# Pool-queue indirect DMAs of the first phase: how many edge-matrix scatters are in flight, and one set of completion semaphores shared by the scatters and the later edge-feature row fetches

A Trainium2 kernel in raw Bass, reviewed for correctness before it was run.

## The reference

~~~python
import numpy as np
import jax
import jax.numpy as jnp
def _softmax(x, axis=-1):
    return jax.nn.softmax(x, axis=axis)
def _gelu(x):
    return jax.nn.gelu(x, approximate=True)
def _silu(x):
    return jax.nn.silu(x)
def _sigmoid(x):
    return jax.nn.sigmoid(x)
def _layernorm(x, axis=-1, eps=1e-05):
    m = jnp.mean(x, axis=axis, keepdims=True)
    v = jnp.var(x, axis=axis, keepdims=True)
    return (x - m) / jnp.sqrt(v + eps)
def _scatter_add(tgt, idx, src, axis=0):
    return tgt.at[idx].add(src)
def _segment_sum(src, seg, n):
    return jax.ops.segment_sum(src, seg, n)
kernel_name = 'mk_gnn_preln_d4_gnn_r16_bba598'
def setup_inputs(seed: int=0):
    np.random.seed(seed)
    _w = jnp.asarray
    def _rec_inputs():
        import jax
        import jax.numpy as jnp
        _gk = jax.random.key(seed)
        x = -0.0005121 + 1.001 * jax.random.normal(jax.random.fold_in(_gk, 1), (6250, 64), jnp.float32)
        src = jax.random.randint(jax.random.fold_in(_gk, 2), (200000,), 0, 6250, jnp.int32)
        dst = jnp.minimum((6250 * jax.random.uniform(jax.random.fold_in(_gk, 3), (200000,)) ** 2.0).astype(jnp.int32), 99999)
        _o = jnp.argsort(dst, stable=True)
        src = src[_o]
        dst = dst[_o]
        edge_attr_32 = -5.16925e-05 + 1.00005 * jax.random.normal(jax.random.fold_in(_gk, 13), (200000, 32), jnp.float32)
        edge_type_4 = jax.random.randint(jax.random.fold_in(_gk, 15), (200000,), 0, 4, jnp.int32)
        return (x, src, dst, edge_attr_32, edge_type_4)
    x, src, dst, edge_attr_32, edge_type_4 = _rec_inputs()
    def _L0_gnn_setup():
        import jax, jax.numpy as jnp
        import numpy as np
        N = 3125
        E = 50000
        H = 64
        K = 4
        STEPS = 4
        def _gru_cell(a, feat, w_ih, w_hh, b_ih, b_hh):
            gi = a @ w_ih.T + b_ih
            gh = feat @ w_hh.T + b_hh
            i_r, i_z, i_n = jnp.split(gi, 3, axis=-1)
            h_r, h_z, h_n = jnp.split(gh, 3, axis=-1)
            r = jax.nn.sigmoid(i_r + h_r)
            z = jax.nn.sigmoid(i_z + h_z)
            n = jnp.tanh(i_n + r * h_n)
            return (1.0 - z) * n + z * feat
        key = jax.random.key(seed)
        ks = jax.random.split(key, 10)
        s = 0.05
        return {'h': jax.random.normal(ks[0], (N, H), jnp.float32), 'W': jax.random.normal(ks[1], (K, H, H), jnp.float32) * s, 'b': jax.random.normal(ks[2], (K, H), jnp.float32) * s, 'w_ih': jax.random.normal(ks[3], (3 * H, H), jnp.float32) * s, 'w_hh': jax.random.normal(ks[4], (3 * H, H), jnp.float32) * s, 'b_ih': jax.random.normal(ks[5], (3 * H,), jnp.float32) * s, 'b_hh': jax.random.normal(ks[6], (3 * H,), jnp.float32) * s, 'src': jax.random.randint(ks[7], (E,), 0, N, dtype=jnp.int32), 'dst': jax.random.randint(ks[8], (E,), 0, N, dtype=jnp.int32), 'etypes': jax.random.randint(ks[9], (E,), 0, K, dtype=jnp.int32)}
    _L0_gnn_all = _L0_gnn_setup()
    _L0_gnn_in = {k: v for k, v in _L0_gnn_all.items() if k in ('W', 'b', 'w_ih', 'w_hh', 'b_ih', 'b_hh')}
    del _L0_gnn_all
    def _L1_gnn_setup():
        import jax, jax.numpy as jnp
        import numpy as np
        N_NODES = 3125
        N_EDGES = 50000
        IN_DIM = 64
        OUT_DIM = 64
        ALPHA = 0.2
        key = jax.random.key(seed)
        k1, k2, k3, k4 = jax.random.split(key, 4)
        x = jax.random.normal(k1, (N_NODES, IN_DIM), dtype=jnp.float32)
        edge_index = jax.random.randint(k2, (2, N_EDGES), 0, N_NODES, dtype=jnp.int64)
        W = jax.random.normal(k3, (OUT_DIM, IN_DIM), dtype=jnp.float32) * (1.0 / np.sqrt(IN_DIM))
        a = jax.random.normal(k4, (1, 2 * OUT_DIM), dtype=jnp.float32) * (1.0 / np.sqrt(2 * OUT_DIM))
        return {'x': x, 'edge_index': edge_index, 'W': W, 'a': a}
    _L1_gnn_all = _L1_gnn_setup()
    _L1_gnn_in = {k: v for k, v in _L1_gnn_all.items() if k in ('W', 'a')}
    del _L1_gnn_all
    def _L2_gnn_setup():
        import jax, jax.numpy as jnp
        import numpy as np
        N_SRC = 6250
        N_DST = 6250
        N_EDGES = 62500
        D = 64
        key = jax.random.key(seed)
        k1, k2, k3 = jax.random.split(key, 3)
        src_emb = jax.random.normal(k1, (N_SRC, D), dtype=jnp.float32)
        edge_src = jax.random.randint(k2, (N_EDGES,), 0, N_SRC, dtype=jnp.int64)
        edge_dst = jax.random.randint(k3, (N_EDGES,), 0, N_DST, dtype=jnp.int64)
        return {'src_emb': src_emb, 'edge_src': edge_src, 'edge_dst': edge_dst, 'num_dst': N_DST}
    _L2_gnn_all = _L2_gnn_setup()
    _L2_gnn_in = {k: v for k, v in _L2_gnn_all.items() if k in ()}
    del _L2_gnn_all
    def _L3_gnn_setup():
        import jax, jax.numpy as jnp
        import numpy as np
        N_NODES = 6250
        N_EDGES = 200000
        EDGE_OUT = 32
        HID = 128
        NODE_OUT = 64
        N_GRAPHS = 16
        key = jax.random.key(seed)
        ks = jax.random.split(key, 9)
        x = jax.random.normal(ks[0], (N_NODES, 64), dtype=jnp.float32)
        edge_index = jax.random.randint(ks[1], (2, N_EDGES), 0, N_NODES, dtype=jnp.int64)
        edge_attr = jax.random.normal(ks[2], (N_EDGES, EDGE_OUT), dtype=jnp.float32)
        u = jax.random.normal(ks[3], (N_GRAPHS, 1), dtype=jnp.float32)
        batch = jnp.sort(jax.random.randint(ks[4], (N_NODES,), 0, N_GRAPHS, dtype=jnp.int64))
        d_in = 3 * EDGE_OUT + 1
        W1 = jax.random.normal(ks[5], (d_in, HID), dtype=jnp.float32) / np.sqrt(d_in)
        b1 = jnp.zeros((HID,), dtype=jnp.float32)
        W2 = jax.random.normal(ks[6], (HID, NODE_OUT), dtype=jnp.float32) / np.sqrt(HID)
        b2 = jnp.zeros((NODE_OUT,), dtype=jnp.float32)
        return {'x': x, 'edge_index': edge_index, 'edge_attr': edge_attr, 'u': u, 'batch': batch, 'W1': W1, 'b1': b1, 'W2': W2, 'b2': b2}
    _L3_gnn_all = _L3_gnn_setup()
    _L3_gnn_in = {k: v for k, v in _L3_gnn_all.items() if k in ('u', 'W1', 'b1', 'W2', 'b2')}
    del _L3_gnn_all
    return {'x': x, 'src': src, 'dst': dst, 'edge_attr_32': edge_attr_32, 'edge_type_4': edge_type_4, 'L0_gnn_W': _L0_gnn_in['W'], 'L0_gnn_b': _L0_gnn_in['b'], 'L0_gnn_w_ih': _L0_gnn_in['w_ih'], 'L0_gnn_w_hh': _L0_gnn_in['w_hh'], 'L0_gnn_b_ih': _L0_gnn_in['b_ih'], 'L0_gnn_b_hh': _L0_gnn_in['b_hh'], 'L1_gnn_W': _L1_gnn_in['W'], 'L1_gnn_a': _L1_gnn_in['a'], 'L3_gnn_u': _L3_gnn_in['u'], 'L3_gnn_W1': _L3_gnn_in['W1'], 'L3_gnn_b1': _L3_gnn_in['b1'], 'L3_gnn_W2': _L3_gnn_in['W2'], 'L3_gnn_b2': _L3_gnn_in['b2']}
def reference(x, src, dst, edge_attr_32, edge_type_4, L0_gnn_W, L0_gnn_b, L0_gnn_w_ih, L0_gnn_w_hh, L0_gnn_b_ih, L0_gnn_b_hh, L1_gnn_W, L1_gnn_a, L3_gnn_u, L3_gnn_W1, L3_gnn_b1, L3_gnn_W2, L3_gnn_b2):
    import jax
    import jax.numpy as jnp
    def _L0_gnn_ref(h, W, b, w_ih, w_hh, b_ih, b_hh, src, dst, etypes):
        import jax, jax.numpy as jnp
        import numpy as np
        N = 3125
        E = 50000
        H = 64
        K = 4
        STEPS = 4
        def _gru_cell(a, feat, w_ih, w_hh, b_ih, b_hh):
            gi = a @ w_ih.T + b_ih
            gh = feat @ w_hh.T + b_hh
            i_r, i_z, i_n = jnp.split(gi, 3, axis=-1)
            h_r, h_z, h_n = jnp.split(gh, 3, axis=-1)
            r = jax.nn.sigmoid(i_r + h_r)
            z = jax.nn.sigmoid(i_z + h_z)
            n = jnp.tanh(i_n + r * h_n)
            return (1.0 - z) * n + z * feat
        num_nodes = h.shape[0]
        def step(feat, _):
            transformed = jnp.einsum('nd,khd->knh', feat, W) + b[:, None, :]
            msgs = transformed[etypes, src]
            a = jax.ops.segment_sum(msgs, dst, num_segments=num_nodes)
            feat = _gru_cell(a, feat, w_ih, w_hh, b_ih, b_hh)
            return (feat, None)
        feat, _ = jax.lax.scan(step, h, None, length=STEPS)
        return feat
    def _L1_gnn_ref(x, edge_index, W, a):
        import jax, jax.numpy as jnp
        import numpy as np
        N_NODES = 3125
        N_EDGES = 50000
        IN_DIM = 64
        OUT_DIM = 64
        ALPHA = 0.2
        num_nodes = x.shape[0]
        h = x @ W.T
        src, dst = (edge_index[0], edge_index[1])
        a_src = a[0, :OUT_DIM]
        a_dst = a[0, OUT_DIM:]
        e = jax.nn.leaky_relu(h[src] @ a_src + h[dst] @ a_dst, ALPHA)
        seg_max = jax.ops.segment_max(e, src, num_segments=num_nodes)
        exp_e = jnp.exp(e - seg_max[src])
        denom = jax.ops.segment_sum(exp_e, src, num_segments=num_nodes)
        attention = exp_e / denom[src]
        h_prime = jax.ops.segment_sum(attention[:, None] * h[src], dst, num_segments=num_nodes)
        return jax.nn.elu(h_prime)
    def _L2_gnn_ref(src_emb, edge_src, edge_dst, num_dst):
        import jax, jax.numpy as jnp
        import numpy as np
        N_SRC = 6250
        N_DST = 6250
        N_EDGES = 62500
        D = 64
        messages = src_emb[edge_src]
        dst_emb = jax.ops.segment_sum(messages, edge_dst, num_segments=num_dst)
        return dst_emb
    def _L3_gnn_ref(x, edge_index, edge_attr, u, batch, W1, b1, W2, b2):
        import jax, jax.numpy as jnp
        import numpy as np
        N_NODES = 6250
        N_EDGES = 200000
        EDGE_OUT = 32
        HID = 128
        NODE_OUT = 64
        N_GRAPHS = 16
        N = x.shape[0]
        row = edge_index[0]
        seg_sum = jax.ops.segment_sum(edge_attr, row, num_segments=N)
        seg_max = jax.ops.segment_max(edge_attr, row, num_segments=N)
        cnt = jax.ops.segment_sum(jnp.ones((edge_attr.shape[0], 1), edge_attr.dtype), row, num_segments=N)
        seg_mean = seg_sum / jnp.maximum(cnt, 1.0)
        seg_max = jnp.where(cnt > 0, seg_max, 0.0)
        h = jnp.concatenate([seg_sum, seg_max, seg_mean, u[batch]], axis=1)
        h = jax.nn.relu(h @ W1 + b1)
        return h @ W2 + b2
    edge_index = jnp.stack([src, dst])
    batch0 = jnp.zeros((6250,), jnp.int32)
    h = jnp.maximum(_layernorm(x, axis=-1), 0.0)
    x = x + _L0_gnn_ref(h, L0_gnn_W, L0_gnn_b, L0_gnn_w_ih, L0_gnn_w_hh, L0_gnn_b_ih, L0_gnn_b_hh, src, dst, edge_type_4)
    h = jnp.maximum(_layernorm(x, axis=-1), 0.0)
    x = x + _L1_gnn_ref(h, edge_index, L1_gnn_W, L1_gnn_a)
    h = jnp.maximum(_layernorm(x, axis=-1), 0.0)
    x = x + _L2_gnn_ref(h, src, dst, 6250)
    h = jnp.maximum(_layernorm(x, axis=-1), 0.0)
    x = x + _L3_gnn_ref(h, edge_index, edge_attr_32, L3_gnn_u, batch0, L3_gnn_W1, L3_gnn_b1, L3_gnn_W2, L3_gnn_b2)
    return x
_drawn_inputs = setup_inputs
def setup_inputs(seed=0):
    import zlib
    import numpy as np
    out = dict(_drawn_inputs(seed))
    spreads = {'L3_gnn_b1': (0.0, 2.0), 'L3_gnn_b2': (0.0, 2.0)}
    factors = {'L0_gnn_b_hh': 2.818, 'L1_gnn_a': 6.761, 'L3_gnn_u': 30.158}
    for name, (base, spread) in spreads.items():
        noise = np.random.default_rng([zlib.crc32(name.encode()), seed]).standard_normal(out[name].shape)
        drawn = base * np.exp(spread * noise) if base else spread * noise
        out[name] = jnp.asarray(drawn.astype(out[name].dtype))
    for name, factor in factors.items():
        out[name] = (out[name] * factor).astype(out[name].dtype)
    return out
~~~

## The kernel before

This version passed the check below.

Parts that the change does not touch are left out, as marked.

~~~python
import concourse.bass as bass
from concourse import mybir
from contextlib import ExitStack
from itertools import count
F32 = mybir.dt.float32
BF16 = mybir.dt.bfloat16
F16 = mybir.dt.float16
F32R = mybir.dt.float32r
I32 = mybir.dt.int32
U16 = mybir.dt.uint16
U8 = mybir.dt.uint8
ALU = mybir.AluOpType
ACT = mybir.ActivationFunctionType
AX = mybir.AxisListType
P = 128
N = 6250
NB = 49
NP = NB * P
D = 64
FA = 32
KT = 4
STEPS = 4
E = 200000
EC = 1568
ET = P * EC
HID = 128
BIG = 3.4028234663852886e38
PAD = 1e38
LP, LC = 125, 1600
SW = 2048
NCOL = (E + P - 1) // P
GC = 16
NGC = (NCOL + GC - 1) // GC
COLS = KT * NP
CB = COLS // 512
SIZE_BITS = 18
TRASH = -(-NP * COLS >> SIZE_BITS) << SIZE_BITS
MARK = 1 << 29
ALL = TRASH + P * SW
LEVELS = 18
ROUNDS = 2 * (LEVELS - 11)
OFF = 1024
HQ = NP // 2
GW = 448
NG = HQ // GW
SEG = 256
NSG = SW // SEG
LIVE = -(-E // SW)
NX = -(-LIVE * NSG // P)
XR = NX * P
APART = 64
XALL = XR * NP + P * NSG * APART
UNIT = 2.0 ** 24
PPS = KT * NB + NX
SLAB = 49
NS = EC // SLAB
LATE = 45
EXTRA_GROUP = 42
EXTRA_BLOCK = 42
LOT = 7
NL = NB // LOT
HALF = 25 * P
SPEC = 24
FIRST = 25
FETCHES = 6
AFLOAT = 4
QW = 1568
NQ = NP // QW
assert NCOL % GC > AFLOAT or NCOL % GC == 0
assert LP * LC == E and LC <= SW and COLS % 512 == 0 and NP * COLS <= TRASH and ALL < MARK
assert NS * SLAB == EC and HQ == NG * GW and NQ * QW == NP and SPEC * P + D == HQ and KT < NX <= 2 * KT
def pieces(c):
    return KT if c <= NB else NX - KT
def walk():
    return [*range(NB - 4), NB, NB + 1, *range(NB - 4, NB)]
def first_pieces():
    found, n = {}, 0
    for c in walk():
        found[c] = n
        n += pieces(c)
    return found
FIRST_OF = first_pieces()
def piece_no(c, k):
    return FIRST_OF[c] + k
def widened_by():
    found, done = [], {"act": 0, "dve": 0}
    for n in range(PPS):
        both = n >= FIRST_OF[NB - 1] or FIRST_OF[NB] <= n < FIRST_OF[NB] + NX
        who = "dve" if both and n % 2 == 0 else "act"
        done[who] += 1
        found.append((who, done[who]))
    return found
WIDENED = widened_by()
RAWS, WIDES, TBUFS, DIRECT = 4, 5, 4, 4
BLOCKS = 2 * NB
def half_pieces():
    found, units = [], []
    for st in range(1, STEPS):
        for h in range(2):
# ... lines 100 to 106 left out
PIECES, HALF_LOADS = half_pieces()
MPS = len(PIECES) // (STEPS - 1)
HALF_AT = MPS // 2
LEAD = WIDES - 1
assert MPS == 2 * (NB * KT + NX)
def by_dve(m):
    return m % 5 in (1, 3)
# ... lines 114 to 127 left out
def products_at():
    found, p = {}, 2
    for c in range(NB):
        for k in ((0, 2) if c % 3 == 0 else (1,)):
            if p < NB:
                found[c, k] = p
                p += 1
    assert p == NB
    return found
PRODUCTS = products_at()
MADE = {KT * c + k + 1: p for (c, k), p in PRODUCTS.items()}
SENT = {0: (0,), 1: (1,)}
for at, p in MADE.items():
    SENT[at + 2] = SENT.get(at + 2, ()) + (p,)
EXTRA_TICK = HALF_AT - 8
LUMP = 4
LUMPS = 2 * FA // LUMP
SLABS = 3
SLAB_US, STEP_US, TICK_US, LATE_US = 78, 850, 1.97, 13
# ... lines 147 to 157 left out
SCANS, STORES = slab_turns()
assert len(SCANS) == NS * LUMPS and max(STORES) < MPS * (STEPS - 1)
GATHERED = {(6, 0): 1, (16, 15): 2, (27, 0): 3}
def node_rows(tile, rows):
# ... lines 162 to 172 left out
def in_turn(js):
    body, tail = js[:-2], js[-2:]
    return [(h, j) for j in body for h in range(2)] + [(h, j) for h in range(2) for j in tail]
def handed_over():
    n, at, cur, found = 0, [0, 0], [0, 0], []
    def run(order):
        nonlocal n
        for h, _ in order:
            n += 1
            at[h], cur[h] = n, 1 - cur[h]
    def both():
        nonlocal n
        n += 1
        for h in range(2):
            at[h], cur[h] = n, 1 - cur[h]
    for k in range(1, 11):
        run([(h, j) for j in range(k) for h in range(2)])
    both()
    both()
    run(in_turn([9, 8, 7, 6, 5, 4, 3, 2, 1, 0]))
    for k in range(12, LEVELS + 1):
        found.append([(at[h], cur[h]) for h in range(2)])
        run([(h, j) for j in range(k - 11) for h in range(2)])
        both()
        run(in_turn([9, 8, 7]))
        found.append([(at[h], cur[h]) for h in range(2)])
        run(in_turn([6, 5, 4, 3, 2, 1, 0]))
    assert cur[0] == cur[1]
    return found, n, cur[0]
TURNS, COMPARED, LAST = handed_over()
def build(nc, x, src, dst, attr, etype, W0, b0, wih, whh, bih, bhh, W1g, a1, u3, W13, b13, W23, b23, out):
    top = ExitStack()
    class Phase(ExitStack):
        stale = []
        def __init__(self):
            super().__init__()
            self.held = []
            self.callback(self.tidy)
        def tidy(self):
            nc.all_engine_barrier()
            for s in Phase.stale:
                nc.release_semaphore(s)
            Phase.stale = self.held
            for s in self.held:
                nc.gpsimd.sem_clear(s)
    def sems(st, *names):
        made_here = [nc.alloc_semaphore(n) for n in names]
        st.held += made_here
        return made_here
    def dma_sems(*names):
        return [nc.alloc_semaphore(n) for n in names]
    made = count()
    def sb(st, name, shape, dt=F32):
        return st.enter_context(nc.sbuf_tensor(f"{name}_{next(made)}", shape, dt))
    ps_all = top.enter_context(nc.psum_tensor("ps_all", [P, 8 * 512], F32))
    def bank(b, n=1):
        return ps_all[:, b * 512:(b + n) * 512]
    def along(ap, n):
        p, k = ap.shape
        return ap.rearrange("p (k a) -> p k a", a=1).broadcast_to((p, k, n))
    def across(ap, k):
# ... lines 234 to 253 left out
    with top:
        mat_d = nc.dram_tensor("mat_d", (ALL, 1), U8).ap()
        mat = mat_d[0:NP * COLS, :].rearrange("(r c) a -> r (c a)", c=COLS)
        ext_d = nc.dram_tensor("ext_d", (XALL, 1), U8).ap()
        ext = ext_d[0:XR * NP, :].rearrange("(r c) a -> r (c a)", c=NP)
        msg_d = nc.dram_tensor("msg_d", (NP * KT, D), F32).ap()
        two_d = nc.dram_tensor("two_d", (NP * KT, 2 * D), F32).ap()
        csum_d = nc.dram_tensor("csum_d", (NP * NP + P, 1), F32).ap()
        csum = csum_d[0:NP * NP, :].rearrange("(r c) a -> r (c a)", c=NP)
        edge_d = nc.dram_tensor("edge_d", (NP * NP + P, 1), U8).ap()
        edges = edge_d[0:NP * NP, :].rearrange("(r c) a -> r (c a)", c=NP)
        base_d = nc.dram_tensor("base_d", (NP, NP), F16).ap()
        F_d = nc.dram_tensor("F_d", (NP, D), F32).ap()
        key2_d = nc.dram_tensor("key2_d", (P * SW,), I32).ap()
        exF_d = nc.dram_tensor("exF_d", (3, NSG, P), F32).ap()
        exT_d = nc.dram_tensor("exT_d", (XR,), I32).ap()
        exC_d = nc.dram_tensor("exC_d", (XR,), F32).ap()
        seg_d = nc.dram_tensor("seg_d", (ET, 2 * FA), F32).ap()
        car_d = nc.dram_tensor("car_d", (P, 2 * FA), F32).ap()
        dot_d = nc.dram_tensor("dot_d", (NP,), F32).ap()
        dot3_d = nc.dram_tensor("dot3_d", (3, NP), BF16).ap()
        iota = sb(top, "iota", [P, P])
        ident = sb(top, "ident", [P, P])
        tri = sb(top, "tri", [P, P])
        ones = sb(top, "ones", [P, P])
        cn_src = sb(top, "cn_src", [P, NB])
        whole = sb(top, "whole", [P, 1])
        state = sb(top, "state", [P, 2 * FA])
        endI = sb(top, "endI", [P, NB], I32)
        rowI = sb(top, "rowI", [P, NB], I32)
        cross = sb(top, "cross", [P, NB])
        ex = {n: sb(top, "ex_" + n, [P, NSG]) for n in ("src", "dst", "type", "cnt")}
        X = sb(top, "X", [P, NB, D])
        two = sb(top, "two", [P, 2 * NP])
        G, R1 = two[:, 0:NP], two[:, NP:2 * NP]
        XI = R1[:, NB * D:NB * D + NB * D].rearrange("p (b f) -> p b f", f=D)
        hot = R1[:, 0:NSG * P].rearrange("p (j n) -> p j n", n=P)
        hotB = R1[:, NSG * P:NSG * (P + NB)].rearrange("p (j n) -> p j n", n=NB)
        with Phase() as ph:
            t = "g_"
            s_ld = sems(ph, *(t + f"piece{k}" for k in range(4)))
            s_cx = sems(ph, t + "compared0", t + "compared1")
            s_pt = sems(ph, t + "keysturned0", t + "keysturned1")
            s_ye = sems(ph, t + "partners0", t + "partners1")
            (s_c, s_z, s_zt, s_in, s_keys, s_v, s_pl, s_ix0, s_ct0, s_ixp, s_ctp, s_ix, s_ct, s_wz, s_xl, s_wl, s_tp, s_wt,
             s_var, s_dev, s_f, s_tr, s_cp, s_zero, s_zx) = sems(ph, *(t + n for n in (
                 "const", "cleared", "zerotile", "edges", "keys", "dve", "nextkeys", "places", "counts", "placesturned",
                 "countsturned", "placed", "counted", "rawclear", "features", "weights", "weightsturned", "weightsset",
                 "var", "dev", "feat", "featturned", "featset", "zeroed", "extrazeroed")))
            s_sc = dma_sems(*(t + f"scattered{k}" for k in range(AFLOAT)))
            s_xs, s_te, s_cg, s_cw = dma_sems(*(t + n for n in ("extraplaced", "extramsgs", "fixin", "fixout")))
            (s_done, s_k2, s_k2o, s_k2l, s_k2s, s_eid, s_exo, s_exl, s_ext, s_exb) = sems(ph, *(t + n for n in (
                "groups", "order", "orderout", "orderin", "orderlast", "edgeids", "extraout", "extrain",
                "extratable", "extrarows")))
            (s_cva, s_cvd, s_us, s_T, s_tm, s_tc, s_csm, s_csr, s_m3) = sems(ph, *(t + n for n in (
                "widenedact", "wideneddve", "pieceused", "msgs", "products", "productsread", "summed", "rowssummed", "extraparts")))
            s_td = sems(ph, *(t + f"msgsout{k}" for k in range(3)))
            s_lh = sems(ph, *(t + f"halfload{k}" for k in range(RAWS)))
            s_ha, s_hd, s_hu, s_ws = sems(ph, *(t + n for n in ("halfact", "halfdve", "halfused", "unscaled")))
            s_ts = sems(ph, t + "partsout0", t + "partsout1")
            s_tl = sems(ph, *(t + f"partsin{k}" for k in range(TBUFS)))
            s_cso = sems(ph, t + "sumout0", t + "sumout1")
            s_mko = sems(ph, t + "maskout0", t + "maskout1")
            (s_mk,) = sems(ph, t + "masked")
            s_base, s_bo = sems(ph, t + "base", t + "baseout")
            (s_eva, s_evd, s_gt, s_sg, s_tt, s_tn, s_h) = sems(ph, *(t + n for n in (
                "agg0", "agg1", "gates", "sigmoid", "pretanh", "tanh", "feature")))
            s_at = dma_sems(*(t + f"fetched{k}" for k in range(FETCHES)))
            s_wr = sems(ph, *(t + f"seg{k}" for k in range(SLABS)))
            (s_exl1, s_xz, s_xi) = sems(ph, *(t + n for n in ("extralanes", "padscleared", "featuresin")))
            (s_su, s_cv) = sems(ph, *(t + n for n in ("slabused", "fixed")))
            step0 = ExitStack()
            ring = sb(step0, "ring", [P, 8, NP], F16)
            T3 = [sb(step0, f"T3{k}", [P, KT, 3 * D], BF16) for k in range(3)]
            T3e = sb(step0, "T3e", [P, NX, 3 * D], BF16)
            cT = sb(step0, "cT", [P, SW], U8)
            step0.close()
            full = sb(ph, "full", [P, WIDES, HQ])
            sb(ph, "kept", [P, 8 - WIDES, NP], F16)
            TR = [sb(ph, f"TR{k}", [P, KT, 2 * D]) for k in range(TBUFS)]
            TRe = sb(ph, "TRe", [P, NX, 2 * D])
            idxT = sb(ph, "idxT", [P, SW], I32)
            one8 = sb(ph, "one8", [P, 1], U8)
            eid = sb(ph, "eid", [P, EC], I32)
            srcK = sb(ph, "srcK", [P, EC + 1])
            t32 = sb(ph, "t32", [P, 3, KT * D])
            flat = X[:, :, :].rearrange("p b f -> p (b f)")
            spare5 = ring[:, 5, :].bitcast(F32)
            RZ = [flat[:, k * 2 * GW:(k + 1) * 2 * GW].rearrange("p (k n) -> p k n", k=2) for k in range(2)]
            eq, eq2 = (flat[:, 4 * GW + k * P:4 * GW + (k + 1) * P] for k in range(2))
            exB = flat[:, 4 * GW + 2 * P:4 * GW + 5 * P].rearrange("p (k n) -> p k n", k=3)
            te = flat[:, 4 * GW + 5 * P:4 * GW + 5 * P + NX * D].rearrange("p (k m) -> p k m", m=D)
            re = flat[:, 0:NX * D].rearrange("p (k m) -> p k m", m=D)
            MK = [flat[:, 512 + k * (QW // 4):512 + (k + 1) * (QW // 4)].bitcast(U8) for k in range(2)]
            r32 = flat[:, 4 * GW + 5 * P + NX * D:4 * GW + 5 * P + NX * D + KT * D]
            idxF = idxT[:, :].bitcast(F32)
            TP = [idxF[:, k * 2 * KT * D:(k + 1) * 2 * KT * D].rearrange("p (k m) -> p k m", k=KT) for k in range(2)]
            tt = [idxF[:, k * GW:(k + 1) * GW] for k in range(2)]
# ... lines 352 to 373 left out
            rs = sb(ph, "rs", [P, 4 * NQ])
            keep = sb(ph, "keep", [P, SLAB])
            keepM = sb(ph, "keepM", [P, SLAB])
            def slot(k, n, dt=F32):
                return ring[:, k, :].bitcast(dt)[:, 0:n]
# ... lines 379 to 383 left out
            S = ring[:, 5:7, :].rearrange("p k n -> p (k n)").bitcast(F32).rearrange("p (b f) -> p b f", f=2 * D)
# ... lines 385 to 388 left out
            CS = [R1[:, k * QW:(k + 1) * QW] for k in range(2)]
            CSlast = flat[:, 0:QW]
            MKlast = flat[:, 4 * GW:4 * GW + QW // 4].bitcast(U8)
            all4 = R1[:, HQ:NP].bitcast(U16)
            slab = [wide_at[:, 0:SLAB * 2 * FA].rearrange("p (c f) -> p c f", f=2 * FA)
                    for wide_at in (R1[:, 0:SLAB * 2 * FA], spare5, R1[:, SLAB * 2 * FA:2 * SLAB * 2 * FA])]
            accs = bank(0, 7).rearrange("p (b n) -> p b n", b=7)
            psT = bank(7)[:, 0:KT * D]
            psE = [bank(k)[:, 0:KT * D] for k in range(2)]
            sumW = QW // 4
            SUMMED = {piece_no(c, KT - 1): c for c in range(NB)}
# ... lines 400 to 432 left out
            def _(pool):
# ... lines 434 to 442 left out
                pool.affine_select(out=tri[:, :], in_=ones[:, :], compare_op=ALU.is_gt, fill=0.0, base=0,
                                   pattern=[[1, P]], channel_multiplier=-1).then_inc(s_c, 1)
                pool.iota(idxT[:, :], [[1, SW]], base=0, channel_multiplier=SW).then_inc(s_c, 1)
                pool.memset(raw8, 0.0).then_inc(s_wz, 1)
                pool.memset(G[:, :], 0.0).then_inc(s_wz, 1)
                pool.wait_ge(s_keys, 1)
                pool.iota(etI, [[1, LC]], base=0, channel_multiplier=LC).then_inc(s_c, 1)
                def extra_placed():
                    pool.wait_ge(s_exo, 1)
                    pool.wait_ge(s_zx, 16 * 4)
                    for j in range(NSG):
                        pool.indirect_dma_start(ext_d, bass.IndirectOffsetOnAxis(i8["place"][:, j:j + 1], 0),
                                                one8[:, :], None).then_inc(s_xs, 16)
                def gathered(st):
                    if st == 0:
                        pool.wait_ge(s_ext, 32)
                        for k in range(3):
                            pool.wait_ge(s_td[k], 16 * ((NB + 2 - k) // 3))
                    else:
                        for p in (NB - 1, NB - 2):
                            pool.wait_ge(s_ts[p % 2], 16 * stores_of(st, p))
                    for g in range(NX):
                        pool.indirect_dma_start(te[:, g, :] if st == 0 else TRe[:, g, :], None, msg_d if st == 0 else two_d,
                                                bass.IndirectOffsetOnAxis(exT[:, g:g + 1], 0)).then_inc(s_te, 16)
                pool.wait_ge(s_zero, 16 * NB * 2)
                for k in range(NCOL):
                    g, a = divmod(k, GC)
                    if g == 0 and a % 2 == 0:
                        pool.wait_ge(s_ix, a // 2 + 1)
                        pool.wait_ge(s_ct, a // 2 + 1)
                    if k >= AFLOAT:
                        pool.wait_ge(s_sc[k % AFLOAT], 16 * (k // AFLOAT))
                    if a == AFLOAT and g:
                        pool.sem_inc(s_done, 1)
                    col = a * P + g
                    pool.indirect_dma_start(mat_d, bass.IndirectOffsetOnAxis(idxT[:, col:col + 1], 0),
                                            cT[:, col:col + 1], None).then_inc(s_sc[k % AFLOAT], 16)
                    if k == EXTRA_GROUP * GC:
                        extra_placed()
                        gathered(0)
                for k in range(AFLOAT):
                    pool.wait_ge(s_sc[k], 16 * ((NCOL - 1 - k) // AFLOAT + 1))
                pool.sem_inc(s_done, 1)
                pool.wait_ge(s_eid, 1)
                pool.wait_ge(s_exl, 16 * 8)
                pool.wait_ge(s_mk, (NB - 1) * NQ)
                for k in range(2):
                    pool.wait_ge(s_cso[k], 16 * (NB - 1) * NQ // 2)
                for n in range(NS):
                    if n == 1:
                        pool.wait_ge(s_us, PPS - 5)
                        pool.wait_ge(s_base, NB)
                    if n == 2:
                        pool.wait_ge(s_csm, NB * NQ)
                        pool.wait_ge(s_mk, NB * NQ)
                        pool.wait_ge(s_bo, 16 * NB)
                        for k in range(2):
                            pool.wait_ge(s_cso[k], 16 * NB * NQ // 2)
                            pool.wait_ge(s_mko[k], 16 * NB * NQ // 2)
                    if n >= SLABS:
                        pool.wait_ge(s_wr[n % SLABS], 16 * (n // SLABS))
                    j, part = divmod(n - 2, 2)
                    if 0 <= j < NSG:
                        if part == 0:
                            if j:
                                pool.wait_ge(s_cw, 32 * j)
                            pool.indirect_dma_start(e1["now"][:, :], None, csum_d,
                                                    bass.IndirectOffsetOnAxis(i8["at"][:, j:j + 1], 0)).then_inc(s_cg, 16)
                        else:
                            pool.wait_ge(s_cv, j + 1)
                            pool.indirect_dma_start(csum_d, bass.IndirectOffsetOnAxis(i1["to"][:, :], 0),
                                                    e1["now"][:, :], None).then_inc(s_cw, 16)
                            pool.indirect_dma_start(edge_d, bass.IndirectOffsetOnAxis(i1["to"][:, :], 0),
                                                    one8[:, :], None).then_inc(s_cw, 16)
                    for c in range(SLAB):
                        at = n * SLAB + c
                        if (n, c) in GATHERED:
                            gathered(GATHERED[n, c])
                        if at >= FETCHES:
                            pool.wait_ge(s_at[at % FETCHES], 16 * (at // FETCHES))
                        pool.indirect_dma_start(slab[n % SLABS][:, c, 0:FA], None, attr,
                                                bass.IndirectOffsetOnAxis(eid[:, at:at + 1], 0)).then_inc(s_at[at % FETCHES], 16)
                pool.wait_ge(s_cw, 32 * NSG)
                for k in (2, 0):
                    pool.wait_ge(s_wr[k], 16 * ((NS - 1 - k) // SLABS + 1))
                pool.memset(XI[:, NB - 1, :], 0.0).then_inc(s_xz, 1)
                pool.wait_ge(s_exl1, 1)
                for j in range(NSG):
                    pool.tensor_scalar(hot[:, j, :], iota[:, :], exL[0][:, j:j + 1], ex["cnt"][:, j:j + 1], ALU.is_equal, ALU.mult)
                    pool.tensor_scalar(hotB[:, j, :], iota[:, 0:NB], exL[1][:, j:j + 1], None, ALU.is_equal)
            @block.sync
            def _(sp):
                cut = 112
                for tile, a in ((srcI, src), (dstI, dst), (etI, etype)):
                    for lo, hi in ((0, cut), (cut, LP)):
                        sp.dma_start(tile[lo:hi, :], a[lo * LC:hi * LC].rearrange("(p c) -> p c", c=LC)).then_inc(s_in, 16)
                sp.wait_ge(s_zt, 1)
                z8 = zt.bitcast(U8)
                for b in range(NB):
                    for k in range(2):
                        sp.dma_start(mat[b * P:(b + 1) * P, k * 2 * NP:(k + 1) * 2 * NP], z8).then_inc(s_zero, 16)
                wide = ext_d[0:XR * NP, :].rearrange("(p c) a -> p (c a)", p=P)
                for k in range(4):
                    lo, hi = k * 2 * NP, min((k + 1) * 2 * NP, NX * NP)
                    sp.dma_start(wide[:, lo:hi], z8[:, 0:hi - lo]).then_inc(s_zx, 16)
                sp.wait_ge(s_zero, 16 * NB * 2)
                sp.wait_ge(s_zx, 16 * 4)
                sp.wait_ge(s_cp, NL)
                sp.wait_ge(s_k2, 1)
                sp.wait_ge(s_wt, 1)
                def sums_sent(b):
                    sp.wait_ge(s_base, b + 1)
# ... lines 555 to 604 left out
            def _(pe):
                def sorting(n):
                    for t in range(ROUNDS):
                        for h in range(2):
# ... lines 609 to 611 left out
                            for a in range(8):
                                col = (8 * h + a) * P
                                mm = pe.transpose(to[:, a * P:(a + 1) * P], Xb[cur][:, col:col + P], ident[:, :])
                            mm.then_inc(s_pt[n], 1)
                pe.wait_ge(s_c, 5)
# ... lines 617 to 761 left out
            def _(act):
# ... lines 763 to 798 left out
                for j in range(NSG):
                    act.wait_ge(s_ctp, j + 1)
                    act.activation(cT[:, j * SEG:(j + 1) * SEG], counted_in(j), ACT.Copy).then_inc(s_ct, 1)
                act.wait_ge(s_exo, 1)
                live, over = LIVE * NSG, XR - LIVE * NSG
# ... lines 804 to 831 left out
                act.wait_ge(s_k2o, 16)
                act.dma_start(eid[:, :], key2_d[0:ET].rearrange("(p c) -> p c", p=P)).then_inc(s_k2l, 16)
                act.wait_ge(s_eid, 1)
                act.dma_start(srcK[1:P, 0:1], srcK[0:P - 1, EC:EC + 1], allow_slow_non_contiguous=True).then_inc(s_k2s, 16)
# ... lines 836 to 886 left out
                def stored(n):
# ... lines 888 to 892 left out
                    act.wait_ge(s_su, n + 1)
                    act.dma_start(seg_d.rearrange("(p c) w -> p (c w)", p=P)[:, n * SLAB * 2 * FA:(n + 1) * SLAB * 2 * FA],
                                  slab[n % SLABS].rearrange("p c w -> p (c w)")).then_inc(s_wr[n % SLABS], 16)
                    j, part = divmod(n, 2)
# ... lines 897 to 952 left out
            def _(dve):
                link = Chain(dve, s_v)
                def sorting(n):
# ... lines 956 to 1030 left out
                    for k in range(12, LEVELS + 1):
# ... lines 1032 to 1040 left out
                        for h, j in in_turn([6, 5, 4, 3, 2, 1, 0]):
                            if j == 6:
                                from_psum(t + 1, h)
                            else:
                                plain(h, j)
                    assert done == COMPARED and cur == [LAST, LAST]
                    dve.wait_ge(s_cx[n], COMPARED)
                def odd_negated():
# ... lines 1049 to 1078 left out
                K = Xb[LAST]
# ... lines 1080 to 1179 left out
                dve.wait_ge(s_k2l, 16)
                link(dve.tensor_scalar(spare, eid[:, :], SIZE_BITS, None, ALU.logical_shift_right))
                dve.tensor_copy(srcK[:, 1:EC + 1], spare)
                link(dve.tensor_scalar(eid[:, :], eid[:, :], (1 << SIZE_BITS) - 1, None, ALU.bitwise_and))
                link(dve.tensor_scalar(eid[:, :], eid[:, :], float(E - 1), None, ALU.min))
                dve.sem_inc(s_eid, 1)
                dve.sem_inc(s_k2, 1)
# ... lines 1187 to 1282 left out
                            dve.wait_ge(s_cso[o % 2], 16 * (n // 2))
                        for h in range(4):
                            at = slice(o * QW + h * sumW, o * QW + (h + 1) * sumW)
                            ad = dve.scalar_tensor_tensor(CS[o % 2][:, h * sumW:(h + 1) * sumW], all4[:, at], 0.0, all4[:, at],
                                                          ALU.mult, ALU.add, accum_out=rs[:, 4 * o + h:4 * o + h + 1])
                        ad.then_inc(s_csm, 1)
                    row_sums(c)
                def row_sums(c):
                    dve.wait_ge(s_csm, (c + 1) * NQ)
                    dve.tensor_reduce(cn_src[:, c:c + 1], rs[:, :], AX.X, ALU.add).then_inc(s_csr, 1)
                    dve.wait_ge(s_csr, c + 1)
                def last_sums(o):
                    n = (NB - 1) * NQ + o
                    if o:
                        dve.wait_ge(s_cso[(o - 1) % 2], 16 * ((n + 1) // 2))
                    for h in range(4):
                        at = all4[:, o * QW + h * sumW:o * QW + (h + 1) * sumW]
                        ad = dve.scalar_tensor_tensor(CSlast[:, h * sumW:(h + 1) * sumW], at, 0.0, at, ALU.mult, ALU.add,
                                                      accum_out=rs[:, 4 * o + h:4 * o + h + 1])
                    ad.then_inc(s_csm, 1)
                    if o == NQ - 1:
                        row_sums(NB - 1)
                def early(c):
                    dve.wait_ge(s_tm, c + 1)
                    if c >= 3:
                        dve.wait_ge(s_td[c % 3], 16 * (c // 3))
                    dve.tensor_tensor(t32[:, c % 3, :], psE[c % 2], biasB[:, :], ALU.add).then_inc(s_tc, 1)
                def scanned(n, part):
                    own = slab[n % SLABS]
                    if part == 0:
                        for k in range(FETCHES):
                            dve.wait_ge(s_at[k], 16 * (((n + 1) * SLAB - 1 - k) // FETCHES + 1))
                        link(dve.tensor_tensor(keep[:, :], srcK[:, n * SLAB + 1:(n + 1) * SLAB + 1], srcK[:, n * SLAB:(n + 1) * SLAB],
                                               ALU.is_equal))
                        link(dve.tensor_scalar(keepM[:, :], keep[:, :], 2.0, 1.0, ALU.mult, ALU.subtract))
                        link(dve.tensor_scalar(keepM[:, :], keepM[:, :], BIG, None, ALU.mult))
                    for f in range(part * LUMP // 2, (part + 1) * LUMP // 2):
                        dve.tensor_tensor_scan(own[:, :, FA + f], keepM[:, :], own[:, :, f], state[:, FA + f:FA + f + 1],
                                               ALU.min, ALU.max)
                        sc = dve.tensor_tensor_scan(own[:, :, f], keep[:, :], own[:, :, f], state[:, f:f + 1], ALU.mult, ALU.add)
                    if part == LUMPS - 1:
                        link(sc)
                        link(dve.tensor_copy(state[:, :], own[:, SLAB - 1, :]))
                        dve.sem_inc(s_su, 1)
                        j, odd = divmod(n, 2)
                        if odd and j < NSG:
                            fixed(j)
                def fixed(j):
                    one = {n: a[:, :] for n, a in e1.items()}
                    own = {n: a[:, j:j + 1] for n, a in ex.items()}
                    dve.wait_ge(s_exb, 16 * (j + 1))
                    dve.wait_ge(s_cg, 16 * (j + 1))
                    dve.tensor_copy(i1["to"][:, :], i1["spare"][:, :])
                    link(dve.tensor_scalar(eq, exB[:, 0, :], own["src"], None, ALU.is_equal))
                    link(dve.scalar_tensor_tensor(eq2, exB[:, 1, :], own["dst"], eq, ALU.is_equal, ALU.mult))
                    link(dve.scalar_tensor_tensor(eq, exB[:, 2, :], 1.0, eq2, ALU.mult, ALU.mult,
                                                  accum_out=one["sum"]))
                    link(dve.scalar_tensor_tensor(eq, exB[:, 2, :], 0.0, eq2, ALU.is_gt, ALU.mult))
                    link(dve.scalar_tensor_tensor(eq2, iota[:, :], six[:, 0:1], eq, ALU.is_lt, ALU.mult,
                                                  accum_out=one["first"]))
                    dve.tensor_scalar(one["a"], one["first"], 0.0, None, ALU.is_equal)
                    link(dve.tensor_scalar(one["b"], own["cnt"], 0.0, None, ALU.is_gt))
# ... lines 1345 to 1418 left out
        with ExitStack() as late:
            H = sb(late, "H", [P, NB, D])
            a_s = sb(late, "a_s", [P, 2, NB])
            PC = [(j * 512, 512, 2) for j in range(6)] + [(6 * 512, P, 1)]
# ... lines 1423 to 1434 left out
            def turned_out(pe, O, s_on, s_tn):
                for j in range(25):
# ... lines 1437 to 1440 left out
                    mm = pe.transpose(bank(g % 2)[:, (j % 4) * P:(j % 4) * P + k], O[0:k, j * P:(j + 1) * P], ident[0:k, 0:k])
                    if j % 4 == 3 or j == 24:
                        mm.then_inc(s_tn, 1)
            def nodes_out(dve, to, s_tn, s_on):
# ... lines 1445 to 1453 left out
            with Phase() as ph:
# ... lines 1455 to 1460 left out
                NC = 3
# ... lines 1462 to 1467 left out
                C = [sb(ph, "C0", [P, NP]), G, R1]
                M = [sb(ph, f"M{k}", [P, NP], U8) for k in range(2)]
                L = [sb(ph, f"L{k}", [P, NP]) for k in range(2)]
# ... lines 1471 to 1477 left out
                HD = [sb(ph, f"HD{k}", [P, D]) for k in range(2)]
                O = C[1]
# ... lines 1480 to 1482 left out
                NU = 12
                NE = NU + 1
                FROM = NU // 2 * 896
# ... lines 1486 to 1488 left out
                UNITS = {NU - 5: ((1, 0),), NU - 3: ((1, 1),), NU - 1: ((1, 6), (1, 2)), 0: ((2, 3),), 2: ((2, 4),), 4: ((2, 5),)}
# ... lines 1490 to 1522 left out
                NLOT = 13
                SOONER = 24
# ... lines 1525 to 1833 left out
            with ExitStack() as ph:
                ph.callback(nc.all_engine_barrier)
                ph.held = []
                NC, NW = 9, 3
# ... lines 1838 to 1847 left out
                F = H
                C = [sb(ph, f"C{k}", [P, HALF], F16) for k in range(NC)]
                W = [sb(ph, f"W{k}", [P, HALF]) for k in range(NW)]
                FR = sb(ph, "FR", [P, NB, 2 * D])
                O = two[:, NB * D:NB * D + HALF]
                rest = NB * D + HALF
                te, te2 = (two[:, rest + k * NX * D:rest + (k + 1) * NX * D].rearrange("p (g f) -> p g f", f=D) for k in range(2))
                TR = sb(ph, "TR", [P, NX, 2 * D])
                exI = sb(ph, "exI", [P, NX], I32)
                exN = sb(ph, "exN", [P, NX])
                MIDDLE, SOON = 42, 7
                NU = NB + NX
# ... lines 1860 to 1862 left out
                AHEAD = NW - 1
                BANKS = [[(j * 512, 512) for j in range(6)] + [(6 * 512, P)], [(j * 512, 512) for j in range(6)]]
                K3 = 3 * FA
                M4 = 4
                NM = (NB + M4 - 1) // M4
                FROM = NU + 14
                rest += 2 * NX * D
                sg = two[:, rest:rest + NB * K3].rearrange("p (b m) -> p b m", m=K3)
                rest += NB * K3
                assert rest + M4 * P <= 2 * NP
                has = sb(ph, "has", [P, NB])
                rc = sb(ph, "rc", [P, NB])
# ... lines 1875 to 1888 left out
                def by_act(u):
                    return u % 2 == 0 or units[u][1] == "extra"
                def widened_of(u):
                    who = by_act(u)
# ... lines 1893 to 1896 left out
                def _(pool):
                    for b in range(NB):
                        pool.indirect_dma_start(sg[:, b, 0:2 * FA], None, seg_d,
                                                bass.IndirectOffsetOnAxis(endI[:, b:b + 1], 0)).then_inc(s_g, 16)
                    pool.wait_ge(s_exi, 1)
                    pool.wait_ge(s_fs, 16)
                    for g in range(NX):
                        pool.indirect_dma_start(te[:, g, :], None, F_d,
                                                bass.IndirectOffsetOnAxis(exI[:, g:g + 1], 0)).then_inc(s_te, 16)
                    pool.wait_ge(s_f, 2)
                    for b in range(NB):
                        pool.indirect_dma_start(cg[:, b, :], None, car_d,
                                                bass.IndirectOffsetOnAxis(rowI[:, b:b + 1], 0)).then_inc(s_k, 16)
                @block.sync
                def _(sp):
# ... lines 1912 to 1932 left out
                def _(dve):
                    link = Chain(dve, s_v)
                    def widen(u):
                        if u >= len(units) or by_act(u):
                            return
                        n = sum(k for _, k in BANKS[units[u][0]])
# ... lines 1939 to 2020 left out
                def _(act):
# ... lines 2022 to 2024 left out
                    def widen(u):
                        if u >= len(units) or not by_act(u):
                            return
                        h, kind, s = units[u]
# ... lines 2029 to 2121 left out
_INS = ["x", "src", "dst", "edge_attr_32", "edge_type_4", "L0_gnn_W", "L0_gnn_b", "L0_gnn_w_ih", "L0_gnn_w_hh",
        "L0_gnn_b_ih", "L0_gnn_b_hh", "L1_gnn_W", "L1_gnn_a", "L3_gnn_u", "L3_gnn_W1", "L3_gnn_b1", "L3_gnn_W2",
        "L3_gnn_b2"]
def kernel(**inputs):
# ... lines 2126 to 2130 left out
    for name in _INS:
        a = np.ascontiguousarray(inputs[name])
        arrays[f"in_{name}"] = a
        args.append(nc.dram_tensor(f"in_{name}", a.shape, mybir.dt.from_np(a.dtype), kind="ExternalInput").ap())
    args.append(nc.dram_tensor("out_x", (N, D), F32, kind="ExternalOutput").ap())
# ... lines 2136 to 2139 left out
~~~

## The change

The change lets up to six edge-matrix scatters be in flight instead of four, while the first 288 columns keep only two, so the depth follows the part of the phase. Scatters and the later attribute-row fetches run one after the other on the Pool queue, so both now rotate over the same six semaphores `s_at`, and `s_sc` goes away. Fetch waits start from the count that the scatters leave behind, given by `scatters_on`; the depth at each column comes from `ahead_of`.

~~~diff
--- before.py
+++ after.py
@@ -61,13 +61,13 @@
 NL = NB // LOT
 HALF = 25 * P
 SPEC = 24
 FIRST = 25
-FETCHES = 6
-AFLOAT = 4
+AFLOAT = 6
+SPARSE, FEW = 288, 2
 QW = 1568
 NQ = NP // QW
-assert NCOL % GC > AFLOAT or NCOL % GC == 0
+assert NCOL % GC > AFLOAT and SPARSE % GC == 0
 assert LP * LC == E and LC <= SW and COLS % 512 == 0 and NP * COLS <= TRASH and ALL < MARK
 assert NS * SLAB == EC and HQ == NG * GW and NQ * QW == NP and SPEC * P + D == HQ and KT < NX <= 2 * KT
 def pieces(c):
     return KT if c <= NB else NX - KT
@@ -199,8 +199,12 @@
         run(in_turn([6, 5, 4, 3, 2, 1, 0]))
     assert cur[0] == cur[1]
     return found, n, cur[0]
 TURNS, COMPARED, LAST = handed_over()
+def ahead_of(k):
+    return FEW if k < SPARSE else AFLOAT
+def scatters_on(k):
+    return 16 * ((NCOL - 1 - k) // AFLOAT + 1)
 def build(nc, x, src, dst, attr, etype, W0, b0, wih, whh, bih, bhh, W1g, a1, u3, W13, b13, W23, b23, out):
     top = ExitStack()
     class Phase(ExitStack):
         stale = []
@@ -299,9 +303,8 @@
              s_var, s_dev, s_f, s_tr, s_cp, s_zero, s_zx) = sems(ph, *(t + n for n in (
                  "const", "cleared", "zerotile", "edges", "keys", "dve", "nextkeys", "places", "counts", "placesturned",
                  "countsturned", "placed", "counted", "rawclear", "features", "weights", "weightsturned", "weightsset",
                  "var", "dev", "feat", "featturned", "featset", "zeroed", "extrazeroed")))
-            s_sc = dma_sems(*(t + f"scattered{k}" for k in range(AFLOAT)))
             s_xs, s_te, s_cg, s_cw = dma_sems(*(t + n for n in ("extraplaced", "extramsgs", "fixin", "fixout")))
             (s_done, s_k2, s_k2o, s_k2l, s_k2s, s_eid, s_exo, s_exl, s_ext, s_exb) = sems(ph, *(t + n for n in (
                 "groups", "order", "orderout", "orderin", "orderlast", "edgeids", "extraout", "extrain",
                 "extratable", "extrarows")))
@@ -317,9 +320,9 @@
             (s_mk,) = sems(ph, t + "masked")
             s_base, s_bo = sems(ph, t + "base", t + "baseout")
             (s_eva, s_evd, s_gt, s_sg, s_tt, s_tn, s_h) = sems(ph, *(t + n for n in (
                 "agg0", "agg1", "gates", "sigmoid", "pretanh", "tanh", "feature")))
-            s_at = dma_sems(*(t + f"fetched{k}" for k in range(FETCHES)))
+            s_at = dma_sems(*(t + f"rowslanded{k}" for k in range(AFLOAT)))
             s_wr = sems(ph, *(t + f"seg{k}" for k in range(SLABS)))
             (s_exl1, s_xz, s_xi) = sems(ph, *(t + n for n in ("extralanes", "padscleared", "featuresin")))
             (s_su, s_cv) = sems(ph, *(t + n for n in ("slabused", "fixed")))
             step0 = ExitStack()
@@ -469,20 +472,21 @@
                     g, a = divmod(k, GC)
                     if g == 0 and a % 2 == 0:
                         pool.wait_ge(s_ix, a // 2 + 1)
                         pool.wait_ge(s_ct, a // 2 + 1)
-                    if k >= AFLOAT:
-                        pool.wait_ge(s_sc[k % AFLOAT], 16 * (k // AFLOAT))
-                    if a == AFLOAT and g:
+                    ahead = k - ahead_of(k)
+                    if ahead >= 0:
+                        pool.wait_ge(s_at[ahead % AFLOAT], 16 * (ahead // AFLOAT + 1))
+                    if a == ahead_of(k) and g:
                         pool.sem_inc(s_done, 1)
                     col = a * P + g
                     pool.indirect_dma_start(mat_d, bass.IndirectOffsetOnAxis(idxT[:, col:col + 1], 0),
-                                            cT[:, col:col + 1], None).then_inc(s_sc[k % AFLOAT], 16)
+                                            cT[:, col:col + 1], None).then_inc(s_at[k % AFLOAT], 16)
                     if k == EXTRA_GROUP * GC:
                         extra_placed()
                         gathered(0)
                 for k in range(AFLOAT):
-                    pool.wait_ge(s_sc[k], 16 * ((NCOL - 1 - k) // AFLOAT + 1))
+                    pool.wait_ge(s_at[k], scatters_on(k))
                 pool.sem_inc(s_done, 1)
                 pool.wait_ge(s_eid, 1)
                 pool.wait_ge(s_exl, 16 * 8)
                 pool.wait_ge(s_mk, (NB - 1) * NQ)
@@ -517,12 +521,12 @@
                     for c in range(SLAB):
                         at = n * SLAB + c
                         if (n, c) in GATHERED:
                             gathered(GATHERED[n, c])
-                        if at >= FETCHES:
-                            pool.wait_ge(s_at[at % FETCHES], 16 * (at // FETCHES))
+                        if at >= AFLOAT:
+                            pool.wait_ge(s_at[at % AFLOAT], scatters_on(at % AFLOAT) + 16 * (at // AFLOAT))
                         pool.indirect_dma_start(slab[n % SLABS][:, c, 0:FA], None, attr,
-                                                bass.IndirectOffsetOnAxis(eid[:, at:at + 1], 0)).then_inc(s_at[at % FETCHES], 16)
+                                                bass.IndirectOffsetOnAxis(eid[:, at:at + 1], 0)).then_inc(s_at[at % AFLOAT], 16)
                 pool.wait_ge(s_cw, 32 * NSG)
                 for k in (2, 0):
                     pool.wait_ge(s_wr[k], 16 * ((NS - 1 - k) // SLABS + 1))
                 pool.memset(XI[:, NB - 1, :], 0.0).then_inc(s_xz, 1)
@@ -1309,10 +1313,10 @@
                     dve.tensor_tensor(t32[:, c % 3, :], psE[c % 2], biasB[:, :], ALU.add).then_inc(s_tc, 1)
                 def scanned(n, part):
                     own = slab[n % SLABS]
                     if part == 0:
-                        for k in range(FETCHES):
-                            dve.wait_ge(s_at[k], 16 * (((n + 1) * SLAB - 1 - k) // FETCHES + 1))
+                        for k in range(AFLOAT):
+                            dve.wait_ge(s_at[k], scatters_on(k) + 16 * (((n + 1) * SLAB - 1 - k) // AFLOAT + 1))
                         link(dve.tensor_tensor(keep[:, :], srcK[:, n * SLAB + 1:(n + 1) * SLAB + 1], srcK[:, n * SLAB:(n + 1) * SLAB],
                                                ALU.is_equal))
                         link(dve.tensor_scalar(keepM[:, :], keep[:, :], 2.0, 1.0, ALU.mult, ALU.subtract))
                         link(dve.tensor_scalar(keepM[:, :], keepM[:, :], BIG, None, ALU.mult))
~~~

## The check

The check is the build for the chip, then a run in the instruction-level simulator with its race detector on. The run must end, and the outputs must be finite and agree with the reference within bounds. The ways it can end:

A. it passes
B. a data race: two accesses to the same memory (SBUF, PSUM or DRAM) that nothing orders, a PSUM bank conflict among them
C. a semaphore race: a wait that different increments can meet, or an increment or clear that is not ordered with a wait and can change what the wait sees
D. deadlock or hang: instructions wait on each other for ever, whether the build finds the cycle, the simulator stops, or the run times out
E. NaN or inf turns up in an output or on the way
F. wrong values: finite, but they differ from the reference by more than the check allows
G. a read of memory that was never written or still holds another tile's data, or an access out of bounds
H. the build refuses the kernel: no space, an operand or instruction that the hardware rules do not allow, or a check of the builder such as low-precision accumulation
I. the chip stops the program with an error

## The review, before the run

**Scatter waits, sparse part.** `NCOL` is 1563. For k < 288 the wait is on DMA k-2, at `16 * (ahead // AFLOAT + 1)` on `s_at[ahead % AFLOAT]`. DMA `ahead` is increment number `ahead // 6 + 1` on that semaphore. The next DMA on it is k+4, which is not issued yet, so only one DMA can meet the wait. Before DMA k is issued on `s_at[k % 6]`, DMA k-6 was already waited for at trip k-4.

**Switch of depth at 288.** Trip 287 waited for 285. Trip 288 waits for 282, which repeats a wait already met (16*48 on `s_at[0]`). Trips 289 to 291 repeat 283 to 285, 292 waits for 286 and 293 for 287. No DMA is skipped, and 292 and 293 reuse the semaphores of 286 and 287 only after waiting for them. Two DMAs are never in flight on one semaphore.

**`s_done`.** The increment fires at `a == ahead_of(k) and g`, after the wait for column 16g. All earlier columns have been waited for by then, so group g-1 is complete. `SPARSE % GC == 0` keeps the depth constant inside a group, so each g from 1 to 97 fires exactly once. The last group has 1563 - 1552 = 11 columns, and a = 6 is reached. With the final increment the total is 98 = `NGC`, as before. At k = 672, where `extra_placed` and `gathered(0)` block the Pool queue, 41 increments have been made. Depth four gave the same number, so no new cycle can form there.

**Handover to the fetches.** `scatters_on(k)` is 16*261 = 4176 for k = 0..2 and 16*260 = 4160 for k = 3..5. The counts sum to 1563. The loop `pool.wait_ge(s_at[k], scatters_on(k))` drains all six before any fetch, so fetches 0 to 5 need no wait of their own. Fetch 6 waits for 4176 + 16 on `s_at[0]`, which is fetch 0. In general `at // 6` fetches precede on that semaphore, matching the code.

**DVE side.** `scanned` adds the same base. For slab 0 the fetch counts are 9 for k = 0 and 8 for the others, 49 in all. The base keeps old scatter increments from satisfying a fetch wait. Later fetches overshooting the value is as before; the waits are monotone.

**Semaphore size and lifetime.** The highest value is 4176 + 4192 = 8368, against 6256 on `s_sc` before. No stated limit is near. `s_at` comes from `dma_sems`, so it is neither cleared nor released in the phase. Four fewer semaphores are allocated.

**Scatter against scatter in DRAM.** Six scatters may now write `mat_d` unordered. `ALL = TRASH + P * SW` leaves one trash byte per sorted slot. Runs carry distinct (row, column) keys, with segment-crossing remainders going to `ext_d`. Columns follow sorted order, so going from four to six adds only pairs that lie further apart. Unordered pairs were already accepted at depth four.

**SBUF sources.** `idxT` and `cT` columns are still gated by `s_ix` and `s_ct` in the first group. Views that later reuse these bytes can still rely on the last `s_done`, issued after the full drain. Slab reuse through `s_wr` is unchanged.

**Asserts and names.** 11 > 6 and 288 % 16 == 0 hold. `ahead_of` and `scatters_on` sit at module level after their constants. Every visible use of `FETCHES` and `s_sc` is replaced. A use in the omitted lines would be a name error at build.

**Numerics, shapes, indices.** Unchanged.

**Least trust.** The depth change at column 288 together with the shared-semaphore offset deserves the least trust; both work out with numbers. What remains is an unseen use of the removed names, or a latent ordering fault exposed by new timing.

Chances: A 0.90, B 0.025, C 0.025, D 0.015, E 0.003, F 0.01, G 0.005, H 0.015, I 0.002.

Forecast: A

## The result

The version passed the check. It also gave the right result on a Trainium2 chip.

## Why

**One semaphore, one DMA in flight.** The Trainium skill, on DMA bandwidth and descriptors, says that two DMAs in flight on one semaphore can let a wait pass before the earlier one has fully landed. The new code keeps clear of this. Before DMA k is issued, DMA k-6, the last one on `s_at[k % AFLOAT]`, has been waited for: at trip k-4 where the depth is two, and at trip k where it is six. The line is `pool.wait_ge(s_at[ahead % AFLOAT], 16 * (ahead // AFLOAT + 1))`. It names the DMA waited for, not the one about to be issued, so it holds at either depth.

If the old form had been kept, with `s_at[k % AFLOAT]` and `16 * (k // AFLOAT)`, the depth would have been six everywhere. With `a == ahead_of(k)` still firing at a = 2 in the early groups, `s_done` would have announced group g-1 when only DMAs up to 16g-4 were known to have landed. The last three scatters of that group could then still be in flight. This was not run.

**Change of depth at 288.** Trip 287 waits for DMA 285. Trips 288 to 291 ask for 282 to 285, which are already met. Trips 292 and 293 ask for 286 and 287, and trip 294 asks for 288, where `s_done` is incremented for group 17. Nothing is skipped.

`SPARSE % GC == 0` matters here. With a switch at 292, group 18 would meet `a == ahead_of(k)` at trip 290 with depth two and again at trip 294 with depth six. One increment too many would let every later `s_done` waiter run a group early. This was not run.

**Last group.** Columns 1552 to 1562 give a = 0 to 10, so a = 6 is reached. `NCOL % GC > AFLOAT` guards this. The loop makes 97 increments and the final one makes 98, which is `NGC`.

**Handover to the row fetches.** `scatters_on` gives 4176 for semaphores 0 to 2 and 4160 for 3 to 5, which is 261 and 260 increments of 16. The counts add up to 1563. `pool.wait_ge(s_at[k], scatters_on(k))` drains every scatter before the first fetch, so the base is exact from then on.

Fetch 6 waits for 4176 + 16 on `s_at[0]`, and `scanned` for slab 0 waits for 4176 + 16*9. Without the base, the DVE wait would have been 144 on a semaphore that stands at 4176 before the first fetch. The scan could have read slab rows that had not been fetched. This was not run.

**Progress.** At k = 672 the Pool queue stops for `extra_placed()` and `gathered(0)`. By then 41 increments of `s_done` have been made at either depth, so the engines that feed those waits see the count they saw before.

**What stays open.** Up to six scatters now write `mat_d` with no order among them. That their targets are distinct rests on the keys and on trash places beyond `TRASH`, and most of the lines that compute these are left out. The simulator run with the race detector and the chip run agree with it, but neither shows how the detector treats data-dependent DRAM addresses. Why the first 288 columns keep depth two, and whether any time was gained, is not shown.

## On a chip

A simulator pass leaves open how DMA completions really interleave on the queues; the skill's DMA page says that DMAs are not ordered among themselves and that only the full count of 16 means the data has landed. Here the chip run also gave the right result, which settles it for that run's inputs and timing only.

## The review in hindsight

The forecast was right. The deciding steps were the two counts done with numbers: the trips around 288 ("No DMA is skipped, and 292 and 293 reuse the semaphores of 286 and 287 only after waiting for them") and the offset ("The counts sum to 1563"). Together they close the semaphore race and the early scan; the paragraph on `s_done` closes the early signal. The count of 41 increments at k = 672 rules out a new cycle there.

The softest step was "Runs carry distinct (row, column) keys". It was stated as fact with no quoted line behind it, and the paragraph then leaned on "Unordered pairs were already accepted at depth four". Depth six adds pairs four and five trips apart that the earlier pass had never left unordered. The runs agreed with the claim; the printed code alone did not prove it.

## What to carry to other kernels

When a DMA window's depth changes in mid-loop, write each wait in terms of the DMA waited for, and trace the trips on both sides of the switch. Check that any signal fired at a fixed offset in a group still fires exactly once per group and only after the whole group has landed. When two loops share rotating semaphores, confirm that the first loop is fully drained if the first DMAs of the second have no wait of their own, that its final count per semaphore is added to every wait of the second loop on every engine, and that no semaphore has two DMAs in flight where a wait counts only one of them.
